# A change to a kernel

A Trainium2 kernel in raw Bass. Each change is traced through the code before it is run; then its result is given, and at the end why.

## The inputs

The reference program's inputs, by name, type and shape:

~~~text
x: float32 [625, 768]
src: int32 [10000]
dst: int32 [10000]
edge_type_8: int32 [10000]
L0_gnn_W1: float32 [8, 768, 768]
L0_gnn_root1: float32 [768, 768]
L0_gnn_b1: float32 [768]
L0_gnn_W2: float32 [8, 768, 768]
L0_gnn_root2: float32 [768, 768]
L0_gnn_b2: float32 [768]
L0_ffn_posembed: float32 [16, 768]
L0_ffn_pos_w: float32 [768, 768]
L0_ffn_pos_b: float32 [768]
L0_ffn_gate_w: float32 [768, 768]
L0_ffn_gate_b: float32 [768]
L0_ffn_eg_w: float32 [16, 384, 768]
L0_ffn_eu_w: float32 [16, 384, 768]
L0_ffn_ed_w: float32 [16, 768, 768]
L0_ffn_sg_w: float32 [768, 1536]
L0_ffn_su_w: float32 [768, 1536]
L0_ffn_sd_w: float32 [1536, 768]
L0_ffn_ln_g: float32 [768]
L0_ffn_ln_b: float32 [768]
L0_ffn_m1_w: float32 [768, 768]
L0_ffn_m1_b: float32 [768]
L0_ffn_m2_w: float32 [768, 768]
L0_ffn_m2_b: float32 [768]
~~~

## The kernel

This version passes the check below. Parts that the changes do not touch are left out, as marked.

~~~python
import math
from contextlib import ExitStack
import concourse.bass as bass
import concourse.mybir as mybir
F32 = mybir.dt.float32
BF16 = mybir.dt.bfloat16
I32 = mybir.dt.int32
U32 = mybir.dt.uint32
ALU = mybir.AluOpType
ACT = mybir.ActivationFunctionType
AX_X = mybir.AxisListType.X
TOK, D = 625, 768
NREL, NEDGE = 8, 10000
NEXP, KTOP = 16, 384
SI = 2 * D
TP = 125
NT = TOK // TP
P = 128
KD = D // P
KK = KTOP // P
# ... lines 21 to 26 left out
HALF = D // 2
BLK, RUN = 3, 256
# ... lines 29 to 31 left out
TOK_HALVES = [(0, 313), (313, 312)]
# ... lines 33 to 55 left out
STAGES = sort_stages()
NS = len(STAGES)
FLIP = [s[0] for s in STAGES].index("flip")
JOIN = [s[0] for s in STAGES].index("join")
MASK = 2 * BANK
NMASK = 3
def comparisons(stage):
    kind, run, dist = stage
    if kind == "sort":
# ... lines 65 to 68 left out
        return 128 * NT
    return KTOP // 2 * NT
APART = [s[:2] for s in STAGES].index(("sort", RUN // 2))
UNITS = [(s, part, parts) for s, stage in enumerate(STAGES)
         for parts in [1 if APART <= s < NS - 1 and comparisons(stage) <= MASK else 2] for part in range(parts)]
NU = len(UNITS)
FIRST = [next((u for u, unit in enumerate(UNITS) if unit[0] >= s), NU) for s in range(NS + 1)]
# ... lines 76 to 81 stand in the diff
    if kind == "sort":
        blocks = runs.rearrange("p (n q) -> p n q", q=2 * run * GRP)
        if dist == run:
            return blocks[:, :, 0:run * GRP], blocks[:, :, run * GRP:2 * run * GRP]
        inner = blocks[:, :, dist * GRP:(2 * run - dist) * GRP].rearrange("p n (m two d) -> p n m two d", two=2,
                                                                        d=dist * GRP)
        return inner[:, :, :, 0, :], inner[:, :, :, 1, :]
    places = runs.rearrange("p (i b t) -> p i b t", b=BLK, t=NT)
    if kind == "join":
        return places[:, :, 0, :], places[:, :, 1, :]
    if kind == "flip":
        return top[:, 128 * NT:384 * NT].rearrange("p (j t) -> p j t", t=NT), places[:, ::-1, 2, :]
# ... lines 94 to 97 left out
    first = dist if kind == "merge" else 0
    inner = top[:, first * NT:(first + KTOP) * NT].rearrange("p (m two d) -> p m two d", two=2, d=dist * NT)
    return inner[:, :, 0, :], inner[:, :, 1, :]
def joined(top):
    rows = top.rearrange("p (j t) -> p j t", t=NT)
    return rows[:, 0:RUN, :], rows[:, RUN:JOINED, :]
def part_of(view, part, parts):
    if parts == 1:
        return view
# ... lines 107 to 112 stand in the diff
    dims = list(view.shape[1:])
    flat = buffer[:, 0:columns(view)]
    if len(dims) == 1:
        return flat
    if len(dims) == 2:
        return flat.rearrange("p (a b) -> p a b", b=dims[1])
    return flat.rearrange("p (a b c) -> p a b c", b=dims[1], c=dims[2])
def bank_pieces(view):
    def rectangles(index, dims, first, count):
# ... lines 122 to 139 left out
    for first in range(0, total, BANK):
        for index, count in rectangles((), dims, first, min(BANK, total - first)):
# ... lines 142 to 144 left out
def build(nc, x, src, dst, etype, gnn, ffn, out):
# ... lines 146 to 152 left out
    with ExitStack() as whole:
        def keep(name, shape, dt=F32):
            return whole.enter_context(nc.sbuf_tensor(name, shape, dt))
# ... lines 156 to 202 left out
        y_tok = keep("y_tok", [TP, NT, D])
# ... lines 204 to 211 left out
def normalise(dve, link, rows, result, stats, mean_var, rstd, eps, std_asked, std_ready):
    for t in range(NT):
        for half in range(2):
# ... lines 215 to 219 left out
    dve.tensor_scalar(rstd[:, :], mean_var[:, :, 1], eps, None, ALU.add).then_inc(std_asked, 1)
# ... lines 221 to 229 left out
    count = [0]
# ... lines 231 to 235 left out
def settle(engine, waits_over):
    engine.sem_inc(waits_over, 1)
def prepare(nc, x, src, dst, etype, ffn, tiles, chunks, ident, neg_ident, ones, pe_t, x_tok, h_tok,
            iota_n, dst_f, msg_idx, seg_idx, cinv_dram, spans, load_relations):
    with ExitStack() as ctx:
        def sb(name, shape, dt=F32):
            return ctx.enter_context(nc.sbuf_tensor(name, shape, dt))
        def sem(name):
            return ctx.enter_context(nc.semaphore(name))
# ... lines 245 to 318 left out
        def _(dve):
# ... lines 320 to 324 left out
            dve.scalar_tensor_tensor(made[:, 1, :], edges_f[:, 2, :], float(NREL), edges_f[:, 1, :],
                                     ALU.mult, ALU.add).then_inc(edges_made, 1)
# ... lines 327 to 332 left out
            dve.tensor_tensor(touches[:, 0, :], touches[:, 0, :], touches[:, 1, :], ALU.mult).then_inc(touch_ready, 1)
# ... lines 334 to 369 left out
            dve.tensor_scalar(pe_max[:, :], pe_max[:, :], -1.0, None, ALU.mult).then_inc(pe_maxed, 1)
            dve.wait_ge(pe_exped, 1)
            link(dve.reciprocal(pe_sum[:, :], pe_sum[:, :]))
            dve.tensor_scalar(pe_rows[:, :, :], pe_rows[:, :, :], pe_sum[:, :], None, ALU.mult).then_inc(pe_scaled, 1)
# ... lines 374 to 432 left out
def messages(nc, layer, w, w_rel, w_loaded, y_dram, cinv_dram, ident, h_tok, h_feat, seg_idx, w_edge, load_root):
    with ExitStack() as ctx:
        def sb(name, shape, dt=F32):
            return ctx.enter_context(nc.sbuf_tensor(f"{name}{layer}", shape, dt))
        def sem(name):
            return ctx.enter_context(nc.semaphore(f"{name}{layer}"))
# ... lines 439 to 492 left out
        def take(engine, copy, mine, took):
            engine.sem_inc(took, 1)
            with engine.Fori(0, NREL // 2) as turn:
                for n in range(mine, 2 * NT, 2):
# ... lines 497 to 499 left out
                    copy(y_out[j][:, t, :].rearrange("p (a b) -> p a b", a=2),
                         slots[n % 2][0:TP, :, 0:HALF]).then_inc(took, 1)
# ... lines 502 to 525 left out
def aggregate(nc, layer, root_w, root_b, root_loaded, tiles, y_dram, x1_dram, ones, x_tok, h_tok, h_feat,
              iota_n, dst_f, msg_idx, w_edge, spans, load_relations, load_gate):
    with ExitStack() as ctx:
        def sb(name, shape, dt=F32):
            return ctx.enter_context(nc.sbuf_tensor(f"{name}_a{layer}", shape, dt))
        def sem(name):
            return ctx.enter_context(nc.semaphore(f"{name}_a{layer}"))
# ... lines 533 to 546 left out
        def spans_of(engine):
            before = 0
            for t in range(NT):
# ... lines 550 to 552 left out
                before = before + count
# ... lines 554 to 567 left out
        def _(pool):
            for _, _, count, before in spans_of(pool):
                with pool.Fori(0, count) as turn:
                    for j in range(NB):
                        pool.wait_ge(idx_copied, (before + turn) * NB + (j + 1))
# ... lines 573 to 578 left out
        def _(pe):
            pe.sem_inc(chunk_done, NB)
            pe.wait_ge(root_loaded, 32)
            for t, _, count, before in spans_of(pe):
# ... lines 583 to 590 left out
                with pe.Fori(0, count) as turn:
                    for j in range(NB):
                        pe.wait_ge(row_got[j], (before + turn) * 16 + 16)
                        pe.wait_ge(hot_ready, (before + turn) * NB + (j + 1))
# ... lines 595 to 603 left out
        def _(dve):
            for t, first, count, before in spans_of(dve):
                with dve.Fori(0, count) as turn:
                    for j in range(NB):
                        dve.wait_ge(chunk_done, (before + turn) * NB + (j + 1))
# ... lines 609 to 630 left out
def experts(nc, ffn, chunks, ident, neg_ident, ones, pe_t, h_tok, h_feat, y_tok, gate_w, gate_b, gate_loaded,
            m1_loaded):
    with ExitStack() as ctx:
        def sb(name, shape, dt=F32):
            return ctx.enter_context(nc.sbuf_tensor(name, shape, dt))
        def sem(name):
            return ctx.enter_context(nc.semaphore(name))
        TURNS = [(t, 0, KK) for t in range(NT - 1)] + [(NT - 1, 0, KK - 1), (NT - 1, KK - 1, KK)]
        NTURN, NGU, NHALF = len(TURNS), KD * len(TOK_HALVES), 2 * NT
        PER_TURN = NTURN + 2 * NGU + 2 * NHALF
        SP = SI // KTOP
        SPF = SP // 2
        SGU = KK * len(TOK_HALVES)
        PIECE = 2 * SGU + NHALF
        PIECES = 2 * NHALF
        LOOP_BASE = PIECES + SPF * PIECE + NHALF
        LAST_BASE = LOOP_BASE + (NEXP - 2) * PER_TURN
        LATE_PIECES = LAST_BASE + PER_TURN - NHALF
# ... lines 649 to 654 stand in the diff
        def before_piece(q, of_expert, of_piece):
            return (0 if q < SPF else NEXP - 1) * of_expert + q * of_piece
        w_exp = sb("w_exp", [P, KD, D])
        w_piece_down = sb("w_piece_down", [P, KK, D])
        feat = sb("feat", [TP, NT * D])
        key = sb("key", [TP, NT * D])
# ... lines 661 to 673 left out
        gate_act = sb("gate_act", [P, 2, TOK_HALVES[0][1]])
        up_act = sb("up_act", [P, 2, TOK_HALVES[0][1]])
        hid = sb("hid", [P, KD, TOK])
        y_part = sb("y_part", [TP, 2, D])
# ... lines 678 to 680 left out
        last_keys = key_top[:, :].rearrange("p (j t) -> p j t", t=NT)
        last_pays = pay_top.rearrange("p (j t) -> p j t", t=NT)
        gu_loaded, down_loaded, loads_sent = sem("gu_loaded"), sem("down_loaded"), sem("loads_sent")
        filled, emptied = sem("filled"), sem("emptied")
        xs_ready, pe_now_ready, feat_ready = sem("xs_ready"), sem("pe_now_ready"), sem("feat_ready")
        hid_ready, y_added = sem("hid_ready"), sem("y_added")
# ... lines 687 to 692 stand in the diff
        def in_banks(view):
            if len(view.shape) != 3 or view.shape[1] % 2 or columns(view) <= BANK:
                return view
            return view.rearrange("p (two r) x -> p two r x", two=2)
        def part_in_banks(view, u):
            s, part, parts = UNITS[u]
            view = part_of(view, part, parts)
            return view if s < JOIN else in_banks(view)
        def fewer(view, u):
            part = UNITS[u][1]
            rows = view[:, part * 128:min(part * 128 + 128, JOINED - RUN), :]
# ... lines 704 to 707 left out
        def results(u):
            s = UNITS[u][0]
            if s == JOIN:
                larger, smaller = joined(key_top[:, :])
                return part_in_banks(larger, u), fewer(smaller, u)
            larger, smaller = [part_in_banks(side, u) for side in pair(key[:, :], key_top[:, :], STAGES[s])]
            return larger, None if s == FLIP else smaller
        def payloads(u):
            s = UNITS[u][0]
            first, second = [part_in_banks(side, u) for side in pair(pay[:, :], pay_top, STAGES[s])]
            if s != JOIN:
                return first, second, first, second
            larger, smaller = joined(pay_top)
            return first, second, part_in_banks(larger, u), fewer(smaller, u)
        def pay_was(u):
            s, part, _ = UNITS[u]
            home = (u % 2) * (NT * KTOP // 2) if s < JOIN else part * (NT * KTOP // 4)
            return shaped_like(pay_side[:, home:NT * KTOP], payloads(u)[0])
        def mask_bank(u):
            return mask_ps[0:TP, (u % NMASK) * MASK:(u % NMASK + 1) * MASK]
        def seed_of(u):
            side, bank = compared(u)[0], mask_bank(u)
# ... lines 730 to 739 left out
        def mask_pieces(u):
            larger, mask = results(u)[0], seed_of(u)
# ... lines 742 to 754 left out
        def beside(products, lag):
            passing, ends = 0, []
            for u in range(1, NU - 3):
                passing += columns(compared(u)[0])
                ends.append(passing)
            whole, made, todo = sum(sum(product[2]) for product in products), 0, {}
            for work, args, parts in products:
                for part, weight in enumerate(parts):
                    made += weight
                    spot = 1 + next(n for n, end in enumerate(ends) if end * whole >= made * passing)
                    if lag == 0:
                        todo.setdefault(spot, []).append((work, args + (part,)))
                if lag > 0:
                    todo.setdefault(spot + lag, []).append((work, args))
            return todo
# ... lines 770 to 775 stand in the diff
            return [[KK * TOK_HALVES[0][1]] * (nk // KK)] * (2 * nf * len(TOK_HALVES))
        def down_parts(nf):
            return [[KK * HALF] * (nf // KK)] * NHALF
        def halves_of(parts):
            return [(t, half, parts[2 * t + half]) for t in range(NT) for half in range(2)]
        @block.sync
        def _(sync):
            by_exp = {n: ffn[n].rearrange("e (k p) n -> e p k n", p=P) for n in ("eg_w", "eu_w", "ed_w")}
            by_piece = {n: ffn[n].rearrange("(k p) (q n) -> q p k n", p=P, n=KTOP) for n in ("sg_w", "su_w")}
            by_piece["sd_w"] = ffn["sd_w"].rearrange("(q k p) n -> q p k n", p=P, k=KK)
# ... lines 786 to 797 left out
            def load_expert(e, base):
# ... lines 799 to 802 left out
                sync.wait_ge(filled, base + (NTURN + 2 * NGU))
# ... lines 804 to 810 left out
            sync.wait_ge(feat_ready, NEXP * NHALF)
# ... lines 812 to 818 left out
        def _(pe):
            def room(n):
                pe.wait_ge(emptied, n - 1)
# ... lines 822 to 828 left out
            def mixed(n, bank, ins, nk, weight, first, count, inputs, loads, part):
                if part == 0:
                    if inputs is not None:
                        pe.wait_ge(emptied, inputs)
# ... lines 833 to 851 left out
            def down(n, bank, t, half, nf, down_w, loads, hids, part):
                if part == 0:
                    if hids is not None:
                        pe.wait_ge(hid_ready, hids + 1)
                        pe.wait_ge(down_loaded, loads * 16)
                    room(n)
                for f in range(part * KK, part * KK + KK):
                    last = pe.matmul(slots[bank][0:TP, 0:HALF], hid[:, f, t * TP:(t + 1) * TP],
                                     down_w[:, f, half * HALF:(half + 1) * HALF], start=(f == 0), stop=(f == nf - 1))
                if part == nf // KK - 1:
                    last.then_inc(filled, 1)
            def gate_products(e, base):
                return [(gate, (base + n, n % 2, e, t, half), parts) for n, (t, half, parts) in
                        enumerate(halves_of(gate_parts))]
            def perceptron(base, inputs, ins, nk, nf, weight, down_w, loads, hids, gate_of):
                places = [(f, first, count, side) for f in range(nf) for first, count in TOK_HALVES for side in range(2)]
                products = [(mixed, (base + n, side, ins, nk, weight(f), first, count, inputs if n == 0 else None,
                                     loads if n == 0 else None), parts)
                            for n, ((f, first, count, side), parts) in enumerate(zip(places, mixed_parts(nk, nf)))]
                base = base + len(products)
# ... lines 872 to 877 stand in the diff
                turns = [(turn, (base + n, n % 2, e, *place), parts)
                         for n, (place, parts) in enumerate(zip(TURNS, turn_parts))]
                return turns + perceptron(base + NTURN, base + NTURN, u_feat, KK, KD,
                                          lambda f: lambda bank, k: w_exp[:, bank * KK + k, f * P:(f + 1) * P], w_exp,
                                          before(e, 1, 1) + 1, before(e, NGU, SGU) + NGU, gate_of)
            def piece(q, base, gate_of=None):
                return perceptron(base, None, h_feat, KD, KK,
                                  lambda f: lambda bank, k: w_exp[:, k, bank * KTOP + f * P:bank * KTOP + (f + 1) * P],
                                  w_piece_down, before_piece(q, 1, 1) + 1, before_piece(q, NGU, SGU) + SGU, gate_of)
            def sort(i, todo):
                for u in range(NU):
                    if results(u)[1] is None:
                        pe.wait_ge(maxed, i * NU + (u + 1))
                    else:
                        pe.wait_ge(minned, i * MINIMA[NU] + MINIMA[u + 1])
                    for operand, mask in mask_pieces(u):
                        last = pe.matmul(mask, neg_ident[0:TP, 0:TP], operand, start=False, stop=True, skip_group_check=True)
                    last.then_inc(mask_made, 1)
                    do(todo.get(u, []))
# ... lines 897 to 912 left out
            products = []
# ... lines 914 to 918 left out
            products = mlp(NEXP - 2, LAST_BASE)
# ... lines 920 to 922 left out
            for work, args, parts in mlp(NEXP - 1, END_BASE):
                for part in range(len(parts)):
                    work(*args, part)
        @block.gpsimd
        def _(pool):
            def set_pe(e):
                if not (isinstance(e, int) and e == 0):
                    pool.wait_ge(xs_ready, e * NT)
                pool.tensor_copy(pe_now[:, :], pe_t[:, :, bass.ds(e, 1)].rearrange("p k a -> p (k a)")).then_inc(pe_now_ready, 1)
                pool.wait_ge(pe_now_ready, e + 1)
            def scale(e, t):
                if not (isinstance(e, int) and e == 0 and t < 2):
                    pool.wait_ge(feat_ready, e * NHALF + 2 * max(t - 1, 0))
# ... lines 936 to 965 stand in the diff
            pool.wait_ge(emptied, NHALF)
# ... lines 967 to 980 stand in the diff
                act.wait_ge(filled, n + 1)
                act.copy(u_feat[:, first:last, t * TP:(t + 1) * TP],
                         slots[bank][:, 0:(last - first) * TP].rearrange("p (k c) -> p k c", c=TP)).then_inc(emptied, 1)
            def mixed(n, bank, pair_n, hids, count):
                act.wait_ge(filled, n + 1)
                if bank == 0:
                    act.wait_ge(hid_ready, hids + max(pair_n, 1))
                    act.activation(gate_act[:, pair_n % 2, 0:count], slots[0][:, 0:count], ACT.Silu).then_inc(emptied, 1)
                else:
                    act.copy(up_act[:, pair_n % 2, 0:count], slots[1][:, 0:count]).then_inc(emptied, 1)
            def take_feat(n, bank, e, t, half):
                act.wait_ge(filled, n + 1)
                if not (isinstance(e, int) and e == 0):
                    act.wait_ge(maxed, (e - 1) * NU + FIRST[1])
                    act.wait_ge(minned, (e - 1) * MINIMA[NU] + MINIMA[FIRST[1]])
                act.copy(feat[:, :].rearrange("p (h x b t) -> p h b x t", h=2, b=BLK, t=NT)[:, half, :, :, t],
                         slots[bank][0:TP, 0:HALF].rearrange("p (b x) -> p b x", b=BLK)).then_inc(feat_ready, 1)
                act.wait_ge(feat_ready, e * NHALF + (2 * t + half + 1))
                act.sem_inc(emptied, 1)
            def summed(n, bank, ys, t, half):
                act.wait_ge(filled, n + 1)
                act.wait_ge(y_added, ys + max(t, 1))
                act.copy(y_part[:, t % 2, half * HALF:(half + 1) * HALF], slots[bank][0:TP, 0:HALF]).then_inc(emptied, 1)
            def gate_products(e, base):
                return [(take_feat, (base + n, n % 2, e, t, half), parts) for n, (t, half, parts) in
                        enumerate(halves_of(gate_parts))]
            def perceptron(base, nk, nf, hids, ys, gate_of):
                counts = [count for _ in range(nf) for _, count in TOK_HALVES for _ in range(2)]
                products = [(mixed, (base + n, n % 2, n // 2, hids, count), parts)
                            for n, (count, parts) in enumerate(zip(counts, mixed_parts(nk, nf)))]
                base = base + len(products)
# ... lines 1012 to 1017 stand in the diff
                turns = [(turned, (base + n, n % 2, *place), parts)
                         for n, (place, parts) in enumerate(zip(TURNS, turn_parts))]
                return turns + perceptron(base + NTURN, KK, KD, before(e, NGU, SGU), before(e, NT, NT), gate_of)
            def piece(q, base, gate_of=None):
                return perceptron(base, KD, KK, before_piece(q, NGU, SGU), before_piece(q, NT, NT), gate_of)
            def preset(q):
                cols = slice(q * NT * D // NSET, (q + 1) * NT * D // NSET)
                act.copy(pay[:, cols], h_mixed[:, cols]).then_inc(pay_set, 1)
            def seed(i, u):
                s, part, _ = UNITS[u]
                if s == 0:
                    act.wait_ge(feat_ready, i * NHALF + NHALF)
                elif part == 0 or s < APART:
                    act.wait_ge(maxed, i * NU + NEEDS[u])
                    act.wait_ge(minned, i * MINIMA[NU] + MINIMA[NEEDS[u]])
                if u >= NMASK or not (isinstance(i, int) and i == 0):
                    act.wait_ge(pays_done, i * NU + (u - NMASK + 1))
                act.copy(seed_of(u), compared(u)[0]).then_inc(seeded, 1)
            def copy_pays(i, u):
                s, part, _ = UNITS[u]
                if s in (0, FLIP):
# ... lines 1039 to 1050 stand in the diff
                    copy_pays(i, u)
                    do(todo.get(u, []))
                    if not last_one and FLIP + 2 <= UNITS[u][0] < FLIP + 2 + NSET:
                        preset(UNITS[u][0] - (FLIP + 2))
                if not last_one:
                    seed(i + 1, 0)
                copy_pays(i, NU - 1)
                act.wait_ge(maxed, i * NU + NU)
                act.wait_ge(minned, i * MINIMA[NU] + MINIMA[NU])
                act.wait_ge(max_ready, i + 1)
                for t in range(NT):
                    act.activation(mlp_in[:, t, :], last_keys[:, 0:KTOP, t], ACT.Exp,
                                   bias=neg_max[:, t:t + 1], accum_out=exp_sum[:, t:t + 1]).then_inc(exp_ready, 1)
            for n in range(NHALF):
                t, half = n // 2, n % 2
                act.wait_ge(filled, n + 1)
                act.copy(h_feat[:, half * KK:half * KK + KK, t * TP:(t + 1) * TP],
                         slots[half][:, 0:KK * TP].rearrange("p (k c) -> p k c", c=TP)).then_inc(emptied, 1)
# ... lines 1069 to 1072 left out
            products = []
# ... lines 1074 to 1080 left out
            products = mlp(NEXP - 2, LAST_BASE)
# ... lines 1082 to 1087 left out
        def _(dve):
            def larger_keys(i, u):
                s, part, _ = UNITS[u]
                dve.wait_ge(seeded, i * NU + (u + 1))
                if s > 0 and (part == 0 or s < APART):
                    dve.wait_ge(mask_made, i * NU + NEEDS[u])
                    settle(dve, sort_waits)
                dve.tensor_tensor(results(u)[0], seed_of(u), compared(u)[1], ALU.max).then_inc(maxed, 1)
            def smaller_keys(i, u):
                smaller, seed, second = results(u)[1], seed_of(u), compared(u)[1]
                if smaller is None:
                    return
                if UNITS[u][0] == JOIN:
                    seed, second = [side[:, 0:smaller.shape[1], :] for side in (seed, second)]
                dve.wait_ge(maxed, i * NU + (u + 1))
                dve.tensor_tensor(smaller, seed, second, ALU.min).then_inc(minned, 1)
            def first_pays(i, u):
                s, part, parts = UNITS[u]
                first, second, larger, _ = payloads(u)
                dve.wait_ge(mask_made, i * NU + (u + 1))
                settle(dve, sort_waits)
                if s == 0:
                    dve.wait_ge(pay_set, i * NSET + NSET)
                    settle(dve, sort_waits)
                    row_b = part_of(pair(h_mixed, None, STAGES[0])[1], part, parts)
                    dve.copy_predicated(first, mask_of(u), row_b)
# ... lines 1114 to 1123 stand in the diff
                first, second, _, smaller = payloads(u)
                mask = mask_of(u)
                if s == 0:
                    row_a = part_of(pair(h_mixed, None, STAGES[0])[0], part, parts)
                    dve.copy_predicated(second, mask, row_a).then_inc(pays_done, 1)
                elif s != FLIP:
# ... lines 1130 to 1135 stand in the diff
            def top_key(i):
                dve.wait_ge(maxed, i * NU + NU)
                dve.tensor_scalar(neg_max[:, :], key_top[:, 0:NT], -1.0, None, ALU.mult).then_inc(max_ready, 1)
            def sort(i, last_one=False):
                for u in range(1, FIRST[APART]):
                    larger_keys(i, u)
                    if u > 1:
                        second_pays(i, u - 2)
                    smaller_keys(i, u)
                    first_pays(i, u - 1)
                second_pays(i, FIRST[APART] - 2)
                for u in range(FIRST[APART], NU):
                    larger_keys(i, u)
                    smaller_keys(i, u)
                    first_pays(i, u - 1)
                    if u == NU - 1:
                        top_key(i)
                    second_pays(i, u - 1)
                if not last_one:
                    larger_keys(i + 1, 0)
                    smaller_keys(i + 1, 0)
                first_pays(i, NU - 1)
                second_pays(i, NU - 1)
                dve.wait_ge(exp_ready, i * NT + NT)
# ... lines 1160 to 1165 stand in the diff
            larger_keys(0, 0)
            smaller_keys(0, 0)
            with dve.Fori(0, NEXP - 1) as i:
                sort(i)
            sort(NEXP - 1, last_one=True)
def output(nc, ffn, tiles, chunks, ident, ones, x1_dram, y_tok, m1, m1_loaded, out):
    with ExitStack() as ctx:
        def sb(name, shape, dt=F32):
            return ctx.enter_context(nc.sbuf_tensor(f"{name}_o", shape, dt))
        def sem(name):
            return ctx.enter_context(nc.semaphore(f"{name}_o"))
# ... lines 1177 to 1184 left out
        hid = sb("hid", [P, KD, TOK])
# ... lines 1186 to 1191 left out
        first_done, hid_ready, second_done, added, stored = (sem("first_done"), sem("hid_ready"), sem("second_done"),
# ... lines 1193 to 1208 left out
        def _(dve):
            link = chain(dve, dve_link)
            normalise(dve, link, y_tok, by_tile(yn), stats, mean_var, rstd, LN_EPS2, std_asked, std_ready).then_inc(normed, 1)
            dve.wait_ge(vectors_loaded, 16 * 3)
            dve.wait_ge(taken, NT)
            for k in range(KD):
                dve.tensor_scalar(yn_feat[:, k, :], yn_feat[:, k, :], ln_g[:, k:k + 1], ln_b[:, k:k + 1],
                                  ALU.mult, ALU.add).then_inc(scaled, 1)
            for t in range(NT):
                dve.wait_ge(second_done, t + 1)
                dve.tensor_tensor(yn[:, t, :].rearrange("p (a b) -> p a b", a=2), slots[t % 2][0:TP, :, 0:HALF],
                                  x1[:, t, :].rearrange("p (a b) -> p a b", a=2), ALU.add).then_inc(added, 1)
        @block.scalar
        def _(act):
# ... lines 1223 to 1227 left out
            for f in range(KD):
# ... lines 1229 to 1232 left out
                last.then_inc(hid_ready, 1)
        @block.tensor
        def _(pe):
# ... lines 1236 to 1242 left out
            for f in range(KD):
                if f >= 2:
                    pe.wait_ge(hid_ready, f - 1)
# ... lines 1246 to 1251 left out
            pe.wait_ge(hid_ready, KD)
# ... lines 1253 to 1264 left out
def kernel(**inputs):
# ... lines 1266 to 1270 left out
    args = {n: nc.dram_tensor(n, a.shape, mybir.dt.from_np(a.dtype), kind="ExternalInput").ap()
# ... lines 1272 to 1277 left out
~~~

## The check

Each version is built for the chip and then run in the instruction-level simulator with its race detector on. The run must end, and the outputs must be finite and agree with the reference within bounds. A version can fail by a data race, a semaphore race, a deadlock, NaN or inf, wrong values, a read of memory that it has not written, or a refusal by the build. The simulator fills memory that was never written with NaN and refuses most reads of bytes that still belong to an earlier tile.

## Change 1, to the kernel above

~~~diff
--- before.py
+++ after.py
@@ -76,6 +76,8 @@
 NEEDS = [u - 1 if 0 < s < APART else FIRST[s] for u, (s, _, _) in enumerate(UNITS)]
 MINIMA = [sum(UNITS[v][0] != FLIP for v in range(u)) for u in range(NU + 1)]
 MOVES = [sum(UNITS[v][0] not in (0, FLIP) for v in range(u)) for u in range(NU + 1)]
+SHARED = [s not in (0, JOIN, FLIP) for s, _, _ in UNITS]
+SUMS = [sum(SHARED[0:u]) for u in range(NU + 1)]
 assert NU % NMASK == 0
 def pair(runs, top, stage):
     kind, run, dist = stage
@@ -107,6 +109,11 @@
     dim = next(d for d in range(1, len(view.shape)) if view.shape[d] > 1)
     cut = (view.shape[dim] + 1) // 2
     return view[(slice(None),) * dim + (slice(0, cut) if part == 0 else slice(cut, view.shape[dim]),)]
+def shares(view):
+    dim = next(d for d in range(1, len(view.shape)) if view.shape[d] > 1)
+    cut = view.shape[dim] - max(1, view.shape[dim] * 3 // 8)
+    index = (slice(None),) * dim
+    return view[index + (slice(0, cut),)], view[index + (slice(cut, view.shape[dim]),)]
 def columns(view):
     return math.prod(view.shape[1:])
 def shaped_like(buffer, view):
@@ -649,6 +656,7 @@
         END_BASE = LATE_PIECES + (SP - SPF) * PIECE
         assert PER_TURN % 2 == LOOP_BASE % 2 == 0
         NSET = 4
+        PAUSED = 6 * KK * HALF
         def before(e, of_expert, of_piece):
             done = SP if isinstance(e, int) and e == NEXP - 1 else SPF
             return e * of_expert + done * of_piece
@@ -687,6 +695,7 @@
         primed, seeded, maxed, minned, mask_made = (sem("primed"), sem("seeded"), sem("maxed"), sem("minned"),
                                                     sem("mask_made"))
         pay_copied, moved, pays_done, pay_set = sem("pay_copied"), sem("moved"), sem("pays_done"), sem("pay_set")
+        pays_added, pays_taken = sem("pays_added"), sem("pays_taken")
         sort_waits = sem("sort_waits")
         max_ready, exp_ready, inv_ready, u_ready = sem("max_ready"), sem("exp_ready"), sem("inv_ready"), sem("u_ready")
         block = ctx.enter_context(nc.Block())
@@ -770,6 +779,9 @@
         def do(todo):
             for work, args in todo:
                 work(*args)
+        def nothing(*args):
+            return
+        PAUSE = (nothing, (), [PAUSED])
         turn_parts = [[(last - first) * TP] for _, first, last in TURNS]
         gate_parts = [[4 * HALF, 3 * HALF]] * NHALF
         def mixed_parts(nk, nf):
@@ -872,6 +884,8 @@
                 if gate_of is not None:
                     products += gate_products(gate_of, base)
                     base = base + NHALF
+                else:
+                    products.append(PAUSE)
                 return products + [(down, (base + n, n % 2, t, half, nf, down_w, loads, hids if n == 0 else None), parts)
                                    for n, (t, half, parts) in enumerate(halves_of(down_parts(nf)))]
             def mlp(e, base, gate_of=None):
@@ -936,30 +950,60 @@
                 pool.tensor_tensor(xs[:, t % 2, :, :], h_feat[:, :, t * TP:(t + 1) * TP],
                                    pe_now[:, :].rearrange("p (k a) -> p k a", a=1).to_broadcast([P, KD, TP]),
                                    ALU.mult).then_inc(xs_ready, 1)
-            def gated(base, nf, ys, gate_of):
-                n, n_gu = 0, nf * len(TOK_HALVES)
-                for f in range(nf):
-                    for first, count in TOK_HALVES:
-                        if gate_of is not None and n == n_gu - 3:
-                            set_pe(gate_of)
-                            for t in range(2):
-                                scale(gate_of, t)
-                        pool.wait_ge(emptied, base + (2 * n + 2))
-                        pool.tensor_tensor(hid[:, f, first:first + count], gate_act[:, n % 2, 0:count],
-                                           up_act[:, n % 2, 0:count], ALU.mult).then_inc(hid_ready, 1)
-                        n += 1
-                base = base + 2 * n_gu
+            def hidden(base, n, f, first, count, gate_of):
                 if gate_of is not None:
-                    for t in range(2, NT):
+                    set_pe(gate_of)
+                    for t in range(2):
                         scale(gate_of, t)
+                pool.wait_ge(emptied, base + (2 * n + 2))
+                pool.tensor_tensor(hid[:, f, first:first + count], gate_act[:, n % 2, 0:count],
+                                   up_act[:, n % 2, 0:count], ALU.mult).then_inc(hid_ready, 1)
+            def add_to_y(n, t):
+                pool.wait_ge(emptied, n + 1)
+                pool.tensor_tensor(y_tok[:, t, :], y_tok[:, t, :], y_part[:, t % 2, :], ALU.add).then_inc(y_added, 1)
+            def perceptron(base, nk, nf, gate_of):
+                places = [(f, first, count, side) for f in range(nf) for first, count in TOK_HALVES for side in range(2)]
+                products = [(hidden, (base, n // 2, f, first, count, gate_of if n == len(places) - 5 else None), parts)
+                            if side == 1 else (nothing, (), parts)
+                            for n, ((f, first, count, side), parts) in enumerate(zip(places, mixed_parts(nk, nf)))]
+                base = base + len(products)
+                if gate_of is not None:
+                    products += [(scale, (gate_of, t + 2), parts) if half == 1 and t + 2 < NT else (nothing, (), parts)
+                                 for t, half, parts in halves_of(gate_parts)]
                     base = base + NHALF
-                for t in range(NT):
-                    pool.wait_ge(emptied, base + (2 * t + 2))
-                    pool.tensor_tensor(y_tok[:, t, :], y_tok[:, t, :], y_part[:, t % 2, :], ALU.add).then_inc(y_added, 1)
+                else:
+                    products.append(PAUSE)
+                return products + [(add_to_y, (base + n, t), parts) if half == 1 else (nothing, (), parts)
+                                   for n, (t, half, parts) in enumerate(halves_of(down_parts(nf)))]
             def mlp(e, base, gate_of=None):
-                gated(base + NTURN, KD, before(e, NT, NT), gate_of)
+                return [(nothing, (), parts) for parts in turn_parts] + perceptron(base + NTURN, KK, KD, gate_of)
             def piece(q, base, gate_of=None):
-                gated(base, KK, before_piece(q, NT, NT), gate_of)
+                return perceptron(base, KD, KK, gate_of)
+            def add_pays(i, u):
+                s, part, _ = UNITS[u]
+                if part == 0 or s < APART:
+                    pool.wait_ge(pays_done, i * NU + NEEDS[u])
+                    pool.wait_ge(pays_taken, i * SUMS[NU] + SUMS[NEEDS[u]])
+                first, second = [shares(side)[1].bitcast(I32) for side in payloads(u)[0:2]]
+                pool.tensor_tensor(shares(pay_was(u))[1].bitcast(I32), first, second, ALU.add).then_inc(pays_added, 1)
+            def take_pays(i, u):
+                first, second = [shares(side)[1].bitcast(I32) for side in payloads(u)[0:2]]
+                pool.wait_ge(moved, i * MOVES[NU] + (MOVES[u] + 1))
+                pool.wait_ge(pays_added, i * SUMS[NU] + (SUMS[u] + 1))
+                pool.tensor_tensor(second, shares(pay_was(u))[1].bitcast(I32), first, ALU.subtract).then_inc(pays_taken, 1)
+            def sort(i, todo):
+                for u in range(NU):
+                    ahead = u - 2 if UNITS[u][0] < APART else u - 1
+                    if u == FIRST[APART]:
+                        take_pays(i, u - 2)
+                    if ahead >= 0 and SHARED[ahead]:
+                        take_pays(i, ahead)
+                    if SHARED[u]:
+                        add_pays(i, u)
+                    for work, args in todo.get(u, []):
+                        work(*args)
+                if SHARED[NU - 1]:
+                    take_pays(i, NU - 1)
             pool.memset(y_tok[:, :, :], 0.0).then_inc(y_added, 1)
             pool.wait_ge(y_added, 1)
             pool.sem_inc(hid_ready, 1)
@@ -967,14 +1011,18 @@
             set_pe(0)
             for t in range(NT):
                 scale(0, t)
+            products = []
             for q in range(SPF):
-                piece(q, PIECES + q * PIECE, 1 if q == SPF - 1 else None)
+                products += piece(q, PIECES + q * PIECE, 1 if q == SPF - 1 else None)
+            sort(0, beside(products, 2))
             with pool.Fori(1, NEXP - 1) as i:
-                mlp(i - 1, (i - 1) * PER_TURN + LOOP_BASE, i + 1)
-            mlp(NEXP - 2, LAST_BASE)
+                sort(i, beside(mlp(i - 1, (i - 1) * PER_TURN + LOOP_BASE, i + 1), 2))
+            products = mlp(NEXP - 2, LAST_BASE)
             for q in range(SPF, SP):
-                piece(q, LATE_PIECES + (q - SPF) * PIECE)
-            mlp(NEXP - 1, END_BASE)
+                products += piece(q, LATE_PIECES + (q - SPF) * PIECE)
+            sort(NEXP - 1, beside(products, 2))
+            for work, args, _ in mlp(NEXP - 1, END_BASE):
+                work(*args)
         @block.scalar
         def _(act):
             def turned(n, bank, t, first, last):
@@ -1012,6 +1060,8 @@
                 if gate_of is not None:
                     products += gate_products(gate_of, base)
                     base = base + NHALF
+                else:
+                    products.append(PAUSE)
                 return products + [(summed, (base + n, n % 2, ys, t, half), parts)
                                    for n, (t, half, parts) in enumerate(halves_of(down_parts(nf)))]
             def mlp(e, base, gate_of=None):
@@ -1039,12 +1089,13 @@
                     return
                 if part == 0 or s < APART:
                     act.wait_ge(pays_done, i * NU + NEEDS[u])
+                    act.wait_ge(pays_taken, i * SUMS[NU] + SUMS[NEEDS[u]])
                 first, second, larger, smaller = payloads(u)
                 if s == JOIN:
                     act.copy(larger, first)
                     act.copy(smaller, second[:, 0:smaller.shape[1], :]).then_inc(pay_copied, 1)
                 else:
-                    act.copy(pay_was(u), first).then_inc(pay_copied, 1)
+                    act.copy(shares(pay_was(u))[0], shares(first)[0]).then_inc(pay_copied, 1)
             def sort(i, todo, last_one=False):
                 for u in range(NU - 1):
                     seed(i, u + 1)
@@ -1114,10 +1165,15 @@
                 elif s == FLIP:
                     dve.wait_ge(pays_done, i * NU + FIRST[FLIP])
                     settle(dve, sort_waits)
+                    dve.wait_ge(pays_taken, i * SUMS[NU] + SUMS[FIRST[FLIP]])
+                    settle(dve, sort_waits)
                     dve.copy_predicated(larger, mask_of(u), second).then_inc(pays_done, 1)
                 else:
                     dve.wait_ge(pay_copied, i * MOVES[NU] + (MOVES[u] + 1))
                     settle(dve, sort_waits)
+                    if SHARED[u]:
+                        dve.wait_ge(pays_added, i * SUMS[NU] + (SUMS[u] + 1))
+                        settle(dve, sort_waits)
                     dve.copy_predicated(larger, mask_of(u), second).then_inc(moved, 1)
             def second_pays(i, u):
                 s, part, parts = UNITS[u]
@@ -1130,6 +1186,8 @@
                     was = pay_was(u)
                     if s == JOIN:
                         mask, was = mask[:, 0:smaller.shape[1], :], first[:, 0:smaller.shape[1], :]
+                    elif SHARED[u]:
+                        smaller, mask, was = [shares(side)[0] for side in (smaller, mask, was)]
                     dve.wait_ge(moved, i * MOVES[NU] + (MOVES[u] + 1))
                     settle(dve, sort_waits)
                     dve.copy_predicated(smaller, mask, was).then_inc(pays_done, 1)
@@ -1160,6 +1218,8 @@
                 dve.reciprocal(exp_sum[:, :], exp_sum[:, :]).then_inc(inv_ready, 1)
                 dve.wait_ge(inv_ready, i + 1)
                 dve.wait_ge(pays_done, i * NU + NU)
+                dve.wait_ge(pays_taken, i * SUMS[NU] + SUMS[NU])
+                settle(dve, sort_waits)
                 for t in range(NT):
                     dve.scalar_tensor_tensor(mlp_in[:, t, :], mlp_in[:, t, :], exp_sum[:, t:t + 1],
                                              last_pays[:, 0:KTOP, t], ALU.mult, ALU.mult).then_inc(u_ready, 1)
~~~

### Trace

1. The diff in order.
 - `SHARED`, `SUMS`: marks and counts units outside stage 0, JOIN and FLIP.
 - `shares(view)`: splits the first free dim wider than 1, with about 3/8 at the end.
 - `PAUSED`, `nothing`, `PAUSE`: an idle product of weight 6*3*384 = 6912.
 - Semaphores `pays_added`, `pays_taken`.
 - PE and act `perceptron`: append PAUSE when no gate follows.
 - Pool: `gated` becomes `hidden`, `scale` and `add_to_y` products with lag 2; new `add_pays`, `take_pays`, `sort`.
 - act `copy_pays`: waits on `pays_taken`, copies only the first share.
 - DVE: extra waits in `first_pays` and before `u_ready`; `second_pays` limited to the first share.

2. Arithmetic. Previously `pay_was` held the old first side. On the last share it now holds `first + second` as int32 bits. DVE then overwrites first with the chosen value, and Pool computes `second = sum - first`. Unswapped: a+b-a = b. Swapped: a+b-b = a. This is exact only if add and subtract wrap. The Trainium skill (GPSIMD Engine Reference) says a Pool add whose inputs and output share one 32-bit integer dtype is exact and wrapping; it says nothing of subtract. `bitcast(I32)` stands on all three operands of both calls, and the skill says the cores add integers natively. The subtract stays the one arithmetic risk. Operands are `pay`, `pay_top` and `pay_side` views; their declarations are left out. PSUM masks are not touched by Pool.

3. Shapes of shares. A dim of 2 gives cut 2 - max(1, 0) = 1; a dim of 8 gives 8 - 3 = 5. Neither share is empty. `pay_was(u)` is shaped like `payloads(u)[0]`, so first, second and the sum split alike. `shares(mask)` needs the mask to have the same dims; `mask_of` is left out.

4. Does anyone read `pay_was` share 1 unwritten? Act writes share 0, `add_pays` share 1. `second_pays` reads `shares(was)[0]`, `take_pays` share 1 after `pays_added >= SUMS[u] + 1`. Every byte read has its writer.

5. Is first overwritten before Pool has read it? DVE waits `pays_added, i * SUMS[NU] + (SUMS[u] + 1)` if SHARED, and `pay_copied` for act's share. Closed. Does Pool overwrite second before DVE has read it? `take_pays` waits `moved`, incremented by that very copy. Closed. DVE's and Pool's writes of second lie in disjoint shares.

6. Next readers of second's last share. Act's `copy_pays` waits `pays_taken` up to `SUMS[NEEDS[u]]` before `pay_copied`, which DVE needs, and Pool's `add_pays` waits the same. For u=2 (s=1, part 0), `NEEDS` is 1: unit 0 is done, and SUMS[1] = 0 as stage 0 is unshared. For u=4, `NEEDS` is 3: SUMS[3] = 1, unit 2 taken, which is the same part of the preceding stage. From APART on, `NEEDS` is FIRST[s], and part 1 follows part 0 on an in-order wait. JOIN goes through act's wait, FLIP through its own `SUMS[FIRST[FLIP]]`, and the final reads through `SUMS[NU]`. All closed.

7. Reuse of `pay_side`. Unit u shares a home with u-2 below JOIN, and share boundaries can differ between stages. Act's and Pool's writes for u wait `pays_done` and `pays_taken` through u-2 (below APART) or through the whole earlier stage. From JOIN on the home is `part` times 480, and part 0 waits for the stage before. At i+1, unit 2 waits `(i+1)*SUMS[NU]`, so all of sort i is taken. Closed.

8. Pool's own order. The skill says consecutive Pool instructions do not order the cores; here each unit's add-to-take pair carries a semaphore wait anyway, and each take-to-add pair that shares bytes is covered by that add's own wait or, for part 1 from APART on, by part 0's. At u = FIRST[APART], Pool takes u-2, then u-1, then adds u; below it takes u-2. After the loop comes NU-1. Each shared unit is taken once in order, so `pays_taken` counts match `SUMS`.

9. Moved Pool work. The old trigger was pair `n_gu - 3`; the new product index is `len(places) - 5` = 2*n_gu - 5, the side 1 of that pair. `hidden` waits `base + 2n + 2`, as before. `scale` runs for t+2 = 2, 3, 4. `add_to_y` on half 1 has n = 2t+1, so it waits `base + 2t + 2`, the old value. Its read of `y_tok` from the preceding piece is ordered because act's `summed` waits `y_added` before refilling `y_part`. The nothing entries carry the same weights as PE's list, so spots agree.

10. Could the interleaving deadlock? Pool performs a product of spot S at iteration S+2, after `take_pays(S+1)`, which needs mask S+1 from PE. So PE must not block at iteration S on that product. Weights: an mlp with gates totals 1875 + 22536 + 26880 + 23040 = 74331. The last sort totals 1875 + 22536 + 23040 + 2*22536 + 2*11520 + 3*6912 = 136299. The unit count is not printable exactly, but the two-part stages give many tens, so roughly one to two thousand per average unit, perhaps twice that in a wide one.

11. Chains under that rate. The first `down` needs the last `hidden`: PAUSE puts 6912 plus a part between, or all gates (26880). PE blocked on pair p+1 needs act's pair p, which needs hidden p-2: about 6 mixed products of 939 lie between, over 5000 in the light case. For `down`, product 2t+2 leads to add 2t-3: five products of at least 1152, 5760. For gates, tile t+2 follows tile t by two gates and a part, 6912. For the first gate: 4*939 + 1536 = 5292. Each exceeds the estimated weight of one unit, so PE issues mask S+1 first.

12. DVE and act in that chain. `first_pays(S+1)` follows `larger_keys(S+2)`, seeded at act's iteration S+1 before its todo; `copy_pays(S+1)` also precedes that todo. Act's wait on `pays_taken` needs Pool takes of earlier units, placed before Pool's own todo of that iteration. The latest spot is NU-4, Pool's at NU-2, inside the loop. `take_pays(NU-1)` needs only `moved`; DVE's final `pays_taken` wait follows its last increment. No cycle shows. Act's lag and the join of its lists are on left-out lines.

13. Semaphores. `pays_added` and `pays_taken` have one incrementing engine, Pool; `pays_done` and `moved` only DVE. Loop values advance by SUMS[NU] each trip. No clear occurs. No buffer is added.

14. Weighing. No unordered access or missing writer shows. The riskiest new access is Pool's write of second's last share, closed by the `moved` wait before and `pays_taken` afterwards. Residual risks are the undocumented exactness of int32 subtract and the tightness of the spot spacing. The forecast is a pass.

Verdict before the run: it passes the check (chance of passing: 73 in 100).

### Result

The version passed the check. It also gave the right result on a Trainium2 chip.

## Why change 1 passed

A near version produced NaN or inf:

~~~text
NonfiniteError: stats_o has 1 nonfinite elements, 0.06666666666666667%
~~~

From that version to this one (the hunks that bear on the fault; 13 others are left out):

~~~diff
--- before.py
+++ after.py
@@ -937,28 +951,58 @@
                                    pe_now[:, :].rearrange("p (k a) -> p k a", a=1).to_broadcast([P, KD, TP]),
                                    ALU.mult).then_inc(xs_ready, 1)
-            def gated(base, nf, ys, gate_of):
-                n, n_gu = 0, nf * len(TOK_HALVES)
-                for f in range(nf):
-                    for first, count in TOK_HALVES:
-                        if gate_of is not None and n == n_gu - 3:
-                            set_pe(gate_of)
-                            for t in range(2):
-                                scale(gate_of, t)
-                        pool.wait_ge(emptied, base + (2 * n + 2))
-                        pool.tensor_tensor(hid[:, f, first:first + count], gate_act[:, n % 2, 0:count],
-                                           up_act[:, n % 2, 0:count], ALU.mult).then_inc(hid_ready, 1)
-                        n += 1
-                base = base + 2 * n_gu
+            def hidden(base, n, f, first, count, gate_of):
                 if gate_of is not None:
-                    for t in range(2, NT):
+                    set_pe(gate_of)
+                    for t in range(2):
                         scale(gate_of, t)
+                pool.wait_ge(emptied, base + (2 * n + 2))
+                pool.tensor_tensor(hid[:, f, first:first + count], gate_act[:, n % 2, 0:count],
+                                   up_act[:, n % 2, 0:count], ALU.mult).then_inc(hid_ready, 1)
+            def add_to_y(n, t):
+                pool.wait_ge(emptied, n + 1)
+                pool.tensor_tensor(y_tok[:, t, :], y_tok[:, t, :], y_part[:, t % 2, :], ALU.add).then_inc(y_added, 1)
+            def perceptron(base, nk, nf, gate_of):
+                places = [(f, first, count, side) for f in range(nf) for first, count in TOK_HALVES for side in range(2)]
+                products = [(hidden, (base, n // 2, f, first, count, gate_of if n == len(places) - 5 else None), parts)
+                            if side == 1 else (nothing, (), parts)
+                            for n, ((f, first, count, side), parts) in enumerate(zip(places, mixed_parts(nk, nf)))]
+                base = base + len(products)
+                if gate_of is not None:
+                    products += [(scale, (gate_of, t + 2), parts) if half == 1 and t + 2 < NT else (nothing, (), parts)
+                                 for t, half, parts in halves_of(gate_parts)]
                     base = base + NHALF
-                for t in range(NT):
-                    pool.wait_ge(emptied, base + (2 * t + 2))
-                    pool.tensor_tensor(y_tok[:, t, :].bitcast(I32), y_tok[:, t, :].bitcast(I32), y_part[:, t % 2, :].bitcast(I32), ALU.subtract).then_inc(y_added, 1)
+                else:
+                    products.append(PAUSE)
+                return products + [(add_to_y, (base + n, t), parts) if half == 1 else (nothing, (), parts)
+                                   for n, (t, half, parts) in enumerate(halves_of(down_parts(nf)))]
             def mlp(e, base, gate_of=None):
-                gated(base + NTURN, KD, before(e, NT, NT), gate_of)
+                return [(nothing, (), parts) for parts in turn_parts] + perceptron(base + NTURN, KK, KD, gate_of)
             def piece(q, base, gate_of=None):
-                gated(base, KK, before_piece(q, NT, NT), gate_of)
+                return perceptron(base, KD, KK, gate_of)
+            def add_pays(i, u):
+                s, part, _ = UNITS[u]
+                if part == 0 or s < APART:
+                    pool.wait_ge(pays_done, i * NU + NEEDS[u])
+                    pool.wait_ge(pays_taken, i * SUMS[NU] + SUMS[NEEDS[u]])
+                first, second = [shares(side)[1].bitcast(I32) for side in payloads(u)[0:2]]
+                pool.tensor_tensor(shares(pay_was(u))[1].bitcast(I32), first, second, ALU.add).then_inc(pays_added, 1)
+            def take_pays(i, u):
+                first, second = [shares(side)[1].bitcast(I32) for side in payloads(u)[0:2]]
+                pool.wait_ge(moved, i * MOVES[NU] + (MOVES[u] + 1))
+                pool.wait_ge(pays_added, i * SUMS[NU] + (SUMS[u] + 1))
+                pool.tensor_tensor(second, shares(pay_was(u))[1].bitcast(I32), first, ALU.subtract).then_inc(pays_taken, 1)
+            def sort(i, todo):
+                for u in range(NU):
+                    ahead = u - 2 if UNITS[u][0] < APART else u - 1
+                    if u == FIRST[APART]:
+                        take_pays(i, u - 2)
+                    if ahead >= 0 and SHARED[ahead]:
+                        take_pays(i, ahead)
+                    if SHARED[u]:
+                        add_pays(i, u)
+                    for work, args in todo.get(u, []):
+                        work(*args)
+                if SHARED[NU - 1]:
+                    take_pays(i, NU - 1)
             pool.memset(y_tok[:, :, :], 0.0).then_inc(y_added, 1)
             pool.wait_ge(y_added, 1)
~~~

The change puts integer arithmetic on float bit patterns. It is sound only where an add is undone by a subtract: `take_pays` computes (a + b) minus the value `first` now holds, on the same `bitcast(I32)` shares, so the other payload returns bit for bit if both operations wrap. The GPSIMD page states exact wrapping for the add only. The `moved` and `pays_added` waits order each subtract after both of its inputs.

The expert sum is not such a pair. It must stay float: `pool.tensor_tensor(y_tok[:, t, :], y_tok[:, t, :], y_part[:, t % 2, :], ALU.add)`. In the near version that line was an `ALU.subtract` on `bitcast(I32)` views, with nothing to undo it. Subtracting float bit patterns as integers gives arbitrary patterns in `y_tok`, which the output's `normalise` reads with its `stats`. The message names one nonfinite element in `stats_o`; likely a huge value in `y_tok` reached it. That rule comes from the code; the message shows only where it surfaced. The near version had none of the payload sharing, so its run tests the sum alone.

The sum line in `add_to_y` has float operands and `ALU.add`, and its wait `n + 1` equals the old `base + (2 * t + 2)`.

The trace in hindsight. The forecast was right. Step 2 worked the integer payload trick through and left the subtract as a risk, and step 9 checked the waits of the y sum but not its dtype or operation, the point of the near version.

Step 11 is false in "about 6 mixed products of 939 lie between, over 5000 in the light case". PE's product 2p + 2 waits for product 2p to empty, act's gate copy of pair p needs hidden p - 2, and that sits at product 2p - 3: five products, 4695. That still exceeds the roughly four thousand that step 10 allows a wide unit.

Step 10's "after `take_pays(S+1)`" holds only from `APART` on. Below it `ahead` is `u - 2`, so iteration S + 2 takes unit S and the condition is looser. Step 12's "needs only `moved`" leaves out the `pays_added` wait in `take_pays`, which Pool's own earlier add satisfies.

Steps 10 and 11 compare with an estimated unit weight; `sort_stages` is left out. Steps 3 and 12 also rest on left-out lines. The passes in simulator and on chip show that the int32 subtract stays within the check's bounds and that the spacing does not deadlock, for the runs made.

To carry over. When a change moves a sum and adds integer arithmetic on bitcast floats nearby, check that each bitcast operation is undone by its inverse on the same bytes and that the moved sum keeps its float operands and `ALU.add`.
